# A change to a kernel

A Trainium2 kernel in raw Bass. Each change is traced through the code before it is run; then its result is given, and at the end why.

## The inputs

From the reference program:

~~~python
kernel_name = 'mk_prb_d1_jaxref_r4_6a2564'
_drawn_inputs = setup_inputs
def setup_inputs(seed: int=0):
    np.random.seed(seed)
    _w = jnp.asarray
    def _L0_attn_setup():
        import jax, jax.numpy as jnp
        import numpy as np
        B, T, D = (2, 512, 256)
        H, W = (16, 64)
        HD = D // H
        key = jax.random.key(seed)
        ks = jax.random.split(key, 5)
        s = 0.02
        return {'x': jax.random.normal(ks[0], (B, T, D), dtype=jnp.float32), 'Wqkv': jax.random.normal(ks[1], (3 * D, D), dtype=jnp.float32) * s, 'bqkv': jax.random.normal(ks[2], (3 * D,), dtype=jnp.float32) * s, 'Wo': jax.random.normal(ks[3], (D, D), dtype=jnp.float32) * s, 'bo': jax.random.normal(ks[4], (D,), dtype=jnp.float32) * s}
    _L0_attn_in = _L0_attn_setup()
    def _L0_ffn_setup():
        import jax, jax.numpy as jnp
        import numpy as np
        DIM = 256
        HIDDEN = 768
        SCALE = 1.0 / 127.0
        def _dequant(w_int, dtype):
            return w_int.astype(dtype) * jnp.asarray(SCALE, dtype)
        key = jax.random.key(seed)
        k_x, k_g, k_u, k_d = jax.random.split(key, 4)
        x = jax.random.normal(k_x, (4, 512, DIM), dtype=jnp.float32)
        w_gate = jax.random.randint(k_g, (HIDDEN, DIM), -127, 128, dtype=jnp.int32)
        w_up = jax.random.randint(k_u, (HIDDEN, DIM), -127, 128, dtype=jnp.int32)
        w_down = jax.random.randint(k_d, (DIM, HIDDEN), -127, 128, dtype=jnp.int32)
        return {'x': x, 'w_gate': w_gate, 'w_up': w_up, 'w_down': w_down}
    _L0_ffn_in = _L0_ffn_setup()
    _d = {'L0_attn_x': _L0_attn_in['x'], 'L0_attn_Wqkv': _L0_attn_in['Wqkv'], 'L0_attn_bqkv': _L0_attn_in['bqkv'], 'L0_attn_Wo': _L0_attn_in['Wo'], 'L0_attn_bo': _L0_attn_in['bo'], 'L0_ffn_w_gate': _L0_ffn_in['w_gate'], 'L0_ffn_w_up': _L0_ffn_in['w_up'], 'L0_ffn_w_down': _L0_ffn_in['w_down']}
    _x0 = _d['L0_attn_x']
    _d['L0_attn_x'] = jax.random.normal(jax.random.fold_in(jax.random.key(seed), 1), (1, 4096, 256), dtype=_x0.dtype)
    del _x0
    return _d
def setup_inputs(seed=0):
    import zlib
    import numpy as np
    out = dict(_drawn_inputs(seed))
    spreads = {}
    factors = {'L0_attn_Wqkv': 64.0, 'L0_attn_bqkv': 64.0, 'L0_attn_Wo': 64.0, 'L0_attn_bo': 64.0}
    for name, (base, spread) in spreads.items():
        noise = np.random.default_rng([zlib.crc32(name.encode()), seed]).standard_normal(out[name].shape)
        drawn = base * np.exp(spread * noise) if base else spread * noise
        out[name] = jnp.asarray(drawn.astype(out[name].dtype))
    for name, factor in factors.items():
        out[name] = (out[name] * factor).astype(out[name].dtype)
    return out
~~~

## The kernel

This version passes the check below. Parts that the changes do not touch are left out, as marked.

~~~python
from contextlib import ExitStack
import numpy as np
import concourse.bass as bass
from concourse import mybir
ALU = mybir.AluOpType
ACT = mybir.ActivationFunctionType
AX = mybir.AxisListType
F32 = mybir.dt.float32
F32R = mybir.dt.float32r
BF16 = mybir.dt.bfloat16
I32 = mybir.dt.int32
P = 128
T, D, HID = 4096, 256, 768
H, HD, W = 16, 16, 64
CH = 256
NC = T // CH
TPC = CH // P
KT = D // P
HT = HID // P
NQ = 4
QH = H // NQ
ROWS = 6 * HD + 1
VALID = 6 * HD
AUG = 112
SELR = W + 3 * H
NEG = -1.0e38
EPS = 1e-5
QSCALE = 1.0 / float(np.sqrt(HD))
WSCALE = 1.0 / 127.0
VW = HD + 1
PRODUCTS = ((0, 0), (0, 1), (0, 2), (1, 0), (1, 1), (2, 0))
GROUPS = ((0, 3, 0), (3, 2, 1), (5, 1, 2))
WQKV, WO, WG = 0, KT * 6, KT * 6 + KT * 2
WU = WG + KT * HT
WD = WU + KT * HT
NBLK = WD + HT * 2
def head_of(g):
    return 8 * (g % 2) + g // 2
def window_mask():
    r, s = np.arange(W)[:, None], np.arange(2 * W)[None, :]
    outside = ((s < W) & (s <= r)) | ((s >= W) & (s - W > r))
    return np.where(outside, NEG, 0.0).astype(np.float32)
def shape_constants():
# ... lines 44 to 53 left out
    return {
# ... lines 55 to 57 left out
        "mask4": np.tile(mask[:, None, :], (1, QH, 1)).astype(bf),
# ... lines 59 to 61 left out
def layer_program(nc, x, Wqkv, bqkv, Wo, bo, w_gate, w_up, w_down,
# ... lines 63 to 68 left out
    scratch = nc.dram_tensor("qk_parts_dram", (2, 2, 3, P, 2 * CH), BF16, kind="Internal").ap()
    with ExitStack() as ctx:
        def sb(name, shape, dt):
            return ctx.enter_context(nc.sbuf_tensor(name, shape, dt))
        def sem(name):
            return ctx.enter_context(nc.semaphore(name))
        def bank(name, dt=F32, n=512):
            return ctx.enter_context(nc.psum_tensor(name, [P, n], dt))
# ... lines 77 to 79 left out
        ps_d = [bank(f"ps_d{i}") for i in range(2)]
# ... lines 81 to 109 left out
        xT_hi = sb("xT_hi", [P, 2, KT, CH], F32R)
        xT_lo = sb("xT_lo", [P, 2, KT, CH], F32R)
# ... lines 112 to 114 left out
        v_f = sb("v_f", [P, TPC * D], F32)
# ... lines 116 to 140 left out
        def pairs(ap):
            return ap.bitcast(F32)
# ... lines 143 to 146 left out
        NAUG = len(aug_fills)
        fills = [(v_win[W:P, 1, 1, :, 1, :, 0:HD], 0.0)]
        fills += [(v_win[:, b, j, part, :, :, HD:VW], (1.0, 0.0)[part]) for part in range(2) for b in range(2) for j in range(TPC)]
        NSET = len(first_fills) + len(fills)
# ... lines 151 to 171 left out
        s_xhi = sem("s_xhi")
        s_xlo = sem("s_xlo")
        s_xbo = sem("s_xbo")
        s_proj = sem("s_proj")
        s_qkf = sem("s_qkf")
# ... lines 177 to 180 left out
        s_vf = sem("s_vf")
# ... lines 182 to 199 left out
        s_gu = sem("s_gu")
        s_tanh = sem("s_tanh")
        s_gt = sem("s_gt")
        s_hf = sem("s_hf")
# ... lines 204 to 209 left out
        s_res = sem("s_res")
        s_done = [sem(f"s_done{i}") for i in range(2)]
        NCONST = 7
        QA, KA, VA = 16 * 3, 16 * 4, 16 * 3
        def wait(eng, s, count):
            if not isinstance(count, int) or count > 0:
                eng.wait_ge(s, count)
        def value(eng, count):
            if isinstance(count, int):
                return count
            register = eng.alloc_register(f"count{nc.next_id()}")
            eng.reg_mov(register, count)
            return eng.snap(register, min_val=0)
        def sweep(eng, step):
            step(0, 0)
            step(1, 1)
            with eng.Fori(1, NC // 2 - 1) as i:
                step(2 * i, 0)
                step(2 * i + 1, 1)
            step(NC - 2, 0)
            step(NC - 1, 1)
        def is_last(c, n=1):
            return isinstance(c, int) and c >= NC - n
        def is_first(c):
            return isinstance(c, int) and c == 0
        def hidden_bank(m):
            return 1 if m in (2, 3) else 0
        def slot_ahead(c, b, k):
            n = k + NQ + 1
            tile = TPC * c + n // NQ
            j = n // NQ
            if isinstance(c, int) and tile >= TPC * NC:
                return None
            return tile, j % TPC, (b if j < TPC else 1 - b), n % NQ
        max_cols_T = ps_s[1][:].bitcast(BF16)[0:SELR, 0:P]
        block = ctx.enter_context(nc.Block())
        @block.sync
        def _(sp):
# ... lines 248 to 273 left out
            def store_parts(c, b, which):
                split, aug = value(sp, 2 * c + which + 1), value(sp, (QA * c, KA * c - 16)[which])
                sp.wait_ge(s_qkmid, split)
                sp.wait_ge(s_qklo, split)
                wait(sp, (s_qaug, s_kaug)[which], aug)
                sp.dma_start(scratch[b, which].rearrange("a p n -> p a n"), qk_parts[:, which]).then_inc(s_store[which], 16)
# ... lines 280 to 298 left out
            def step(c, b):
                c0, c1 = value(sp, c), value(sp, c + 1)
                if not is_last(c, 2):
                    sp.wait_ge(s_xbo, c1)
                    sp.wait_ge(s_xn, c1)
                    sp.dma_start(x_in[:, b], x_c[c + 2]).then_inc(s_xin[b], 16)
                if not is_last(c):
                    lay_out_qk(c + 1, 1 - b)
                    lay_out_v(c + 1, 1 - b)
                if not is_first(c):
                    sp.wait_ge(s_res, c0)
                    sp.dma_start(out_c[c - 1], out_rows[:, 1 - b].rearrange("p (j d) -> p j d", j=TPC)) \
                        .then_inc(s_done[1 - b], 16)
                if not is_last(c, 2):
                    store_parts(c + 2, b, 0)
# ... lines 314 to 318 left out
            sweep(sp, step)
            sp.wait_ge(s_res, NC)
            sp.dma_start(out_c[NC - 1], out_rows[:, 1].rearrange("p (j d) -> p j d", j=TPC)).then_inc(s_done[1], 16)
            sp.wait_ge(s_done[0], 16 * (NC // 2))
            sp.wait_ge(s_done[1], 16 * (NC // 2))
        @block.tensor
        def _(pe):
            def dense(dst, stat_hi, stat_lo, mov_hi, mov_lo, first, last):
                pairs = [(stat_hi, mov_hi), (stat_lo, mov_hi), (stat_hi, mov_lo)]
                pairs = [(a, m) for a, m in pairs if a is not None and m is not None]
                for n, (a, m) in enumerate(pairs):
                    mm = pe.matmul(dst, a, m, start=first and n == 0, stop=last and n == len(pairs) - 1,
                                   skip_group_check=True)
                return mm
            def weight_blocks():
                blocks = [(raw_qkv[:, o, k * P:(k + 1) * P], 0) for k in range(KT) for o in range(6)]
                blocks += [(raw_o[:, o, k * P:(k + 1) * P], 1) for k in range(KT) for o in range(2)]
                for n in range(2):
                    src = raw_f[:, n].rearrange("p (o d) -> p o d", o=HT)
                    blocks += [(src[:, o, k * P:(k + 1) * P], 2 + n) for k in range(KT) for o in range(HT)]
                src = raw_f[:, 2].rearrange("p (o d) -> p o d", o=2)
                blocks += [(src[:, o, k * P:(k + 1) * P], 4) for k in range(HT) for o in range(2)]
                return blocks
            blocks = weight_blocks()
            def transpose_weights(n):
                for i in range(4):
                    src, come = blocks[4 * n + i]
                    if come < 2:
                        pe.wait_ge(s_raw[come], 16)
                    else:
                        pe.wait_ge(s_int, come - 1)
                    dst = ps_d[n % 2][:, i * P:(i + 1) * P]
                    if 4 * n + i < 6 * KT and (4 * n + i) % 6 < 4:
                        dst = dst.rearrange("p (d h) -> p h d", d=HD)
                        src = src.rearrange("p (a n) -> p a n", a=1)
                    mm = pe.transpose(dst, src, identity[:])
                mm.then_inc(s_wT, 1)
            def transpose_x(c, bank=0):
                pe.wait_ge(s_xn, c + 1)
                for k in range(KT):
                    for j in range(TPC):
                        mm = pe.transpose(ps_d[bank][:, k * CH + j * P:k * CH + (j + 1) * P],
                                          xn[:, j, k * P:(k + 1) * P], identity[:])
                mm.then_inc(s_xT, 1)
            def project(c, b, q_or_k, bank):
                for m in range(2):
                    for k in range(KT):
                        blk = WQKV + k * 6 + 2 * q_or_k + m
                        mm = dense(ps_d[bank][:, m * CH:(m + 1) * CH], w_hi[:, blk], w_lo[:, blk],
                                   xT_hi[:, b, k], xT_lo[:, b, k], k == 0, k == KT - 1)
                mm.then_inc(s_proj, 1)
            def project_v(c, b):
                for j in range(TPC):
                    for k in range(KT):
                        blk = WQKV + k * 6 + 4
                        tok = slice(j * P, (j + 1) * P)
                        mm = dense(ps_d[0][:, j * D:(j + 1) * D], xT_hi[:, b, k, tok], xT_lo[:, b, k, tok],
                                   w_hi[:, blk:blk + 2].rearrange("p a n -> p (a n)"),
                                   w_lo[:, blk:blk + 2].rearrange("p a n -> p (a n)"), k == 0, k == KT - 1)
                mm.then_inc(s_proj, 1)
            def transpose_y(c):
                pe.wait_ge(s_y, 4 * (c + 1))
                for k in range(KT):
                    for j in range(TPC):
                        mm = pe.transpose(ps_d[1][:, k * CH + j * P:k * CH + (j + 1) * P],
                                          y[:, j, k * P:(k + 1) * P], identity[:])
                mm.then_inc(s_yT, 1)
            def output(c, b, j, exact):
                dst = ps_d[1][:, j * D:(j + 1) * D]
                for k in range(KT):
                    tok = slice(k * CH + j * P, k * CH + (j + 1) * P)
                    blk = WO + k * 2
                    dense(dst, yT_hi[:, tok], yT_lo[:, tok],
                          w_hi[:, blk:blk + 2].rearrange("p a n -> p (a n)"),
                          w_lo[:, blk:blk + 2].rearrange("p a n -> p (a n)"), k == 0, False)
                for k in range(HT):
                    blk = WD + k * 2
                    tok = slice(j * P, (j + 1) * P)
                    mm = dense(dst, h_hi[:, b, k, tok], h_lo[:, b, k, tok],
                               w_hi[:, blk:blk + 2].rearrange("p a n -> p (a n)"),
                               None if exact else w_lo[:, blk:blk + 2].rearrange("p a n -> p (a n)"),
                               False, k == HT - 1)
                if j == TPC - 1:
                    mm.then_inc(s_out, 1)
            def gate_up(c, b, m, exact):
                for n, first in enumerate((WG, WU)):
                    for k in range(KT):
                        blk = first + k * HT + m
                        mm = dense(ps_d[hidden_bank(m)][:, n * CH:(n + 1) * CH], w_hi[:, blk],
                                   None if exact else w_lo[:, blk], xT_hi[:, b, k], xT_lo[:, b, k],
                                   k == 0, k == KT - 1)
                mm.then_inc(s_gu, 1)
            def scores_by_query(t, j, b, u):
                n = NQ * t + u
                wait(pe, s_max, n - 1)
                pe.matmul(ps_s[u % 2][:], pair_eye[:], mask_quad[:], start=True, stop=False, skip_group_check=True)
                for i in range(QH):
                    g = QH * u + i
                    for half in range(2):
                        tok = j * P + half * W
                        mm = pe.matmul(ps_s[u % 2][half * W:(half + 1) * W, i * P:(i + 1) * P],
                                       q_aug[b][0:ROWS, g // 2, g % 2, tok:tok + W],
                                       k_aug[b][0:ROWS, g // 2, g % 2, tok:tok + P],
                                       start=False, stop=(i == QH - 1), skip_group_check=True)
                mm.then_inc(s_s, 1)
            def transpose_max(t):
                pe.wait_ge(s_nm, 5 * (t + 1))
                pe.transpose(max_cols_T, max_cols[:], identity_b[:]).then_inc(s_mT, 1)
            def scores_by_key(t, j, b, u):
                n = NQ * t + u
                wait(pe, s_exp, n - 1)
                for i in range(QH):
# ... lines 431 to 433 left out
                    for half in range(2):
                        tok = j * P + half * W
                        mm = pe.matmul(ps_t[u % 2][:, i * P + half * W:i * P + (half + 1) * W],
                                       k_aug[b][0:ROWS, g // 2, g % 2, tok:tok + P],
                                       q_aug[b][0:ROWS, g // 2, g % 2, tok:tok + W],
                                       start=False, stop=True, skip_group_check=True)
                mm.then_inc(s_t, 1)
            def weighted_v(t, j, b, u):
                n = NQ * t + u
                pe.wait_ge(s_phi, n + 1)
                pe.wait_ge(s_plo, n + 1)
                wait(pe, s_y, 2 * t - 1 + u // 2)
                dst = ps_y[u // 2]
                for i in range(QH):
                    g = QH * u + i
                    col = (g % 8) * 2 * VW
                    o = dst[:, col:col + 2 * VW].rearrange("p (a v) -> p a v", a=2)
                    hi, lo = p_hi[:, u % 2, i * P:(i + 1) * P], p_lo[:, u % 2, i * P:(i + 1) * P]
                    v_hi, v_lo = v_win[:, b, j, 0, :, head_of(g)], v_win[:, b, j, 1, :, head_of(g)]
                    pe.matmul(o, hi, v_hi, start=True, stop=False, skip_group_check=True)
                    pe.matmul(o, hi, v_lo, start=False, stop=False, skip_group_check=True)
                    mm = pe.matmul(o, lo, v_hi, start=False, stop=True, skip_group_check=True)
                mm.then_inc(s_pv, 1)
            def fillers(c, b, k, exact):
                nb = 1 - b
                if k == 0:
                    if not is_last(c):
                        pe.wait_ge(s_hf, HT * c + 2)
                        project_v(c + 1, nb)
                elif k == 1:
                    pe.wait_ge(s_hf, HT * c + 3)
                    gate_up(c, b, 3, exact)
                elif k == 2:
                    if not is_last(c):
                        pe.wait_ge(s_vf, c + 2)
                    gate_up(c, b, 4, exact)
                    if not is_first(c):
                        pe.wait_ge(s_hf, HT * c + 4)
                        transpose_y(c - 1)
                elif k == 3:
                    transpose_max(TPC * c + 1)
                    pe.wait_ge(s_hf, HT * c + 5)
                    gate_up(c, b, 5, exact)
                    if not is_first(c):
                        pe.wait_ge(s_yhi, c)
                        pe.wait_ge(s_ylo, c)
                        pe.wait_ge(s_hhi, HT * c)
                        pe.wait_ge(s_hlo, HT * c)
                        output(c - 1, nb, 0, exact)
                elif k == 4:
                    if not is_last(c, 2):
                        pe.wait_ge(s_hf, HT * c + 6)
                        transpose_x(c + 2)
                    if not is_first(c):
                        output(c - 1, nb, 1, exact)
                elif k == 5 and not is_last(c):
                    if not is_last(c, 2):
                        if is_first(c):
                            pe.wait_ge(s_hf, 4)
                        else:
                            pe.wait_ge(s_res, c)
                        pe.wait_ge(s_xhi, c + 3)
                        pe.wait_ge(s_xlo, c + 3)
                        project(c + 2, b, 0, bank=1)
                    else:
                        pe.wait_ge(s_hf, HT * c + 6)
                    gate_up(c + 1, nb, 0, exact)
                elif k == 6 and not is_last(c):
                    if not is_last(c, 2):
                        pe.wait_ge(s_qkf, 4 * c + 10)
                        project(c + 2, b, 1, bank=1)
                    pe.wait_ge(s_hf, HT * c + 7)
                    gate_up(c + 1, nb, 1, exact)
                elif k == 7 and not is_last(c):
                    transpose_max(TPC * c + 2)
                    if not is_last(c, 2):
                        pe.wait_ge(s_qkf, 4 * c + 12)
                    else:
                        pe.wait_ge(s_res, c)
                    gate_up(c + 1, nb, 2, exact)
            def step(c, b, exact):
                for k in range(TPC * NQ):
                    j, u = k // NQ, k % NQ
                    t = TPC * c + j
                    ahead = slot_ahead(c, b, k)
                    if u == 0:
                        pe.wait_ge(s_mrow, t + 1)
                    if ahead is not None:
                        if k == NQ - 1:
                            pe.wait_ge(s_qaug, QA * (c + 2))
                            pe.wait_ge(s_kaug, KA * (c + 2) - 16)
                        scores_by_query(*ahead)
                    scores_by_key(t, j, b, u)
                    fillers(c, b, k, exact)
                    if k == 1:
                        pe.wait_ge(s_vwin, VA * (c + 1))
                    if k > 0:
                        before = k - 1
                        weighted_v(TPC * c + before // NQ, before // NQ, b, before % NQ)
                    elif not is_first(c):
                        weighted_v(t - 1, 1, 1 - b, NQ - 1)
            def all_steps(exact):
                gate_up(0, 0, 0, exact)
                pe.wait_ge(s_hf, 1)
                gate_up(0, 0, 1, exact)
                gate_up(0, 0, 2, exact)
                sweep(pe, lambda c, b: step(c, b, exact))
                weighted_v(2 * NC - 1, 1, 1, NQ - 1)
                pe.wait_ge(s_hf, HT * NC)
                transpose_y(NC - 1)
                pe.wait_ge(s_yhi, NC)
                pe.wait_ge(s_ylo, NC)
                pe.wait_ge(s_hhi, HT * NC)
                pe.wait_ge(s_hlo, HT * NC)
                for j in range(TPC):
                    output(NC - 1, 1, j, exact)
            pe.wait_ge(s_ident, 16)
            for n in range(3):
# ... lines 552 to 555 left out
            pe.transpose(ps_t[1][:, 0:4], bqk_rows_dh[:], identity[0:4, 0:4]).then_inc(s_bqT, 1)
            pe.wait_ge(s_wlo, 2)
            transpose_x(0, bank=1)
            pe.wait_ge(s_xhi, 1)
            pe.wait_ge(s_xlo, 1)
            pe.wait_ge(s_wlo, 3)
            project(0, 0, 0, bank=0)
            project(0, 0, 1, bank=1)
            pe.wait_ge(s_qkf, 2)
            project_v(0, 0)
            pe.wait_ge(s_qkf, 4)
            transpose_weights(3)
            pe.wait_ge(s_wlo, 4)
            transpose_x(1, bank=1)
            pe.wait_ge(s_vf, 1)
            pe.wait_ge(s_xhi, 2)
            pe.wait_ge(s_xlo, 2)
            project(1, 1, 0, bank=0)
            project(1, 1, 1, bank=1)
            for n in range(4, NBLK // 4):
                if n == 4:
                    pe.wait_ge(s_qkf, 6)
                elif n == 5:
                    pe.wait_ge(s_qkf, 8)
                pe.wait_ge(s_wlo, n - 1)
                transpose_weights(n)
            pe.wait_ge(s_const, 16 * NCONST)
            pe.wait_ge(s_qaug, QA)
            pe.wait_ge(s_kaug, KA - 16)
            pe.wait_ge(s_augset, NAUG)
            for u in range(NQ):
# ... lines 587 to 601 left out
        def _(act):
            def f32(ap):
                return ap.bitcast(F32)
            def normalise(c, b):
                act.wait_ge(s_ln, 4 * (c + 1))
                wait(act, s_xT, c)
                for j in range(TPC):
                    ins = act.activation(xn[:, j], x_in[:, b, j], ACT.Identity, scale=rstd[:, j:j + 1], bias=shift[:, j:j + 1])
                ins.then_inc(s_xn, 1)
            def x_high(c, b, bank=0):
                act.wait_ge(s_xT, c + 1)
                wait(act, s_gu, HT * (c - 1))
                act.activation(xT_hi[:, b].rearrange("p k t -> p (k t)"), ps_d[bank][:], ACT.Copy).then_inc(s_xhi, 1)
            def qk_out(c, which, bank):
                act.wait_ge(s_proj, 3 * c + which + 1)
                wait(act, s_qklo, 2 * (c - 1) + which + 1)
                wait(act, s_store[which], 16 * c)
                for dst, signal in ((qk_parts[:, which, 0], s_qkhi), (qk_f[:, which], s_qkf)):
                    for m in range(2):
                        bias = bq_scaled[:, m:m + 1] if which == 0 else bqk[:, 2 + m:3 + m]
                        act.activation(dst[:, m * CH:(m + 1) * CH], ps_d[bank][:, m * CH:(m + 1) * CH],
                                       ACT.Identity, bias=bias, scale=(QSCALE, 1.0)[which]).then_inc(signal, 1)
            def y_high(c):
                act.wait_ge(s_yT, c + 1)
                wait(act, s_out, c)
                act.activation(yT_hi[:], ps_d[1][:], ACT.Copy).then_inc(s_yhi, 1)
            def exponentials(t, u):
                n = NQ * t + u
                act.wait_ge(s_t, n + 1)
                wait(act, s_plo, n - 1)
                act.activation(p_f[:, u % 2], ps_t[u % 2][:], ACT.Exp).then_inc(s_exp, 1)
            def p_high(t, u):
                n = NQ * t + u
                act.wait_ge(s_exp, n + 1)
                wait(act, s_pv, n - 1)
                act.activation(p_hi[:, u % 2], p_f[:, u % 2], ACT.Copy).then_inc(s_phi, 1)
            def gate_tanh(c, m):
                act.wait_ge(s_gu, HT * c + m + 1)
                wait(act, s_gt, HT * c + m - 1)
                src = ps_d[hidden_bank(m)]
                act.activation(tanh_g[:, m % 2], src[:, 0:CH], ACT.Tanh, scale=0.5 * WSCALE).then_inc(s_tanh, 1)
            def h_high(c, b, m):
                act.wait_ge(s_hf, HT * c + m + 1)
                wait(act, s_out, c - 1)
                act.activation(h_hi[:, b, m], h_f[:, m % 2], ACT.Copy).then_inc(s_hhi, 1)
            def max_out(t, j):
                act.wait_ge(s_mT, t + 1)
                wait(act, s_t, NQ * (t - 1))
                act.activation(max_rows[:, j], max_cols_T, ACT.Copy).then_inc(s_mrow, 1)
            def step(c, b):
                nb = 1 - b
                for k in range(TPC * NQ):
                    j, u = k // NQ, k % NQ
                    t = TPC * c + j
                    exponentials(t, u)
                    if u == NQ - 1 and not (is_last(c) and j == 1):
                        max_out(t + 1, 1 - j)
                    p_high(t, u)
                    if k in (0, 2, 3, 4):
                        h_high(c, b, (2, None, 3, 4, 5)[k])
                    elif k >= 6 and not is_last(c):
                        h_high(c + 1, nb, k - 6)
                    if 1 <= k < 4:
                        gate_tanh(c, k + 2)
                    if k == 2 and not is_first(c):
                        y_high(c - 1)
                    elif k == 3 and not is_last(c, 2):
                        normalise(c + 2, b)
                    elif k == 4 and not is_last(c, 2):
                        x_high(c + 2, b)
                    elif k == 5 and not is_last(c, 2):
                        qk_out(c + 2, 0, bank=1)
                    elif k == 6 and not is_last(c, 2):
                        qk_out(c + 2, 1, bank=1)
                    if k >= 5 and not is_last(c):
                        gate_tanh(c + 1, k - 5)
            def weights_high(n):
                act.wait_ge(s_wT, n + 1)
                act.activation(w_hi[:, 4 * n:4 * n + 4].rearrange("p a n -> p (a n)"), ps_d[n % 2][:],
                               ACT.Copy).then_inc(s_whi, 1)
            normalise(0, 0)
            act.wait_ge(s_bqin, 16)
            act.activation(bqk_rows_dh[:].rearrange("m (d h) -> m d h", d=HD), bqk_in[:].rearrange("m (h d) -> m d h", d=HD),
                           ACT.Copy).then_inc(s_bqr, 1)
            for n in range(3):
# ... lines 687 to 691 left out
            act.wait_ge(s_bq, 2)
            qk_out(0, 0, bank=0)
            qk_out(0, 1, bank=1)
            weights_high(3)
            normalise(1, 1)
            x_high(1, 1, bank=1)
            qk_out(1, 0, bank=0)
            qk_out(1, 1, bank=1)
            for n in range(4, NBLK // 4):
                weights_high(n)
# ... lines 702 to 713 left out
        def _(dve):
            def f32(ap):
                return ap.bitcast(F32)
            def moments(c, b):
                dve.wait_ge(s_xin[b], 16 * ((c - b) // 2 + 1) if isinstance(c, int) else 8 * (c - b) + 16)
                wait(dve, s_ln, 4 * c)
                for j in range(TPC):
                    ins = dve.bn_stats(stats[:, j], x_in[:, b, j])
                ins.then_inc(s_stats, 1)
            def mean_and_variance(c):
                for j in range(TPC):
                    ins = dve.bn_aggr(meanvar[:, j], stats[:, j])
                ins.then_inc(s_mv, 1)
            def x_low(c, b, bank=0):
                dve.wait_ge(s_xhi, c + 1)
                dve.tensor_tensor(xT_lo[:, b].rearrange("p k t -> p (k t)"), ps_d[bank][:],
                                  f32(xT_hi[:, b].rearrange("p k t -> p (k t)")), ALU.subtract).then_inc(s_xlo, 1)
            def qk_middle(c, which):
                dve.wait_ge(s_qkr, 2 * c + which + 1)
                dve.tensor_copy(qk_parts[:, which, 1], qk_f[:, which]).then_inc(s_qkmid, 1)
            def v_out(c):
                dve.wait_ge(s_proj, 3 * c + 3)
                if is_first(c):
                    dve.wait_ge(s_const, 16 * NCONST)
                wait(dve, s_vlo, c)
                dve.tensor_tensor(v_f[:].rearrange("p (j n) -> p j n", j=TPC), ps_d[0][:].rearrange("p (j n) -> p j n", j=TPC),
                                  bv[:].rearrange("p (a n) -> p a n", a=1).to_broadcast([P, TPC, D]), ALU.add).then_inc(s_vf, 1)
            def v_high(c, b):
                dve.wait_ge(s_vf, c + 1)
                wait(dve, s_pv, 8 * (c - 1))
                wait(dve, s_vwin, VA * c)
                dve.tensor_copy(v_win[:, b, :, 0, 1, :, 0:HD], v_f[:].rearrange("p (j h d) -> p j h d", j=TPC, h=H)).then_inc(s_vhi, 1)
            def y_low(c):
                dve.wait_ge(s_yhi, c + 1)
                dve.tensor_tensor(yT_lo[:], ps_d[1][:], f32(yT_hi[:]), ALU.subtract).then_inc(s_ylo, 1)
            def residual(c, b):
                dve.wait_ge(s_out, c + 1)
                dve.wait_ge(s_xbo, c + 1)
                wait(dve, s_done[b], 16 * ((c - b) // 2) if isinstance(c, int) else 8 * (c - b))
                dve.tensor_tensor(out_rows[:, b], ps_d[1][:], x_bo[:, b].rearrange("p j d -> p (j d)"), ALU.add).then_inc(s_res, 1)
            def maxima(t, j, u):
                n = NQ * t + u
                dve.wait_ge(s_s, n + 1)
                if u == 0:
                    wait(dve, s_nm, 5 * (t - 1))
                dve.tensor_reduce(row_max[:, j, QH * u:QH * u + QH], ps_s[u % 2][:].rearrange("p (h s) -> p h s", h=QH),
                                  AX.X, ALU.max).then_inc(s_max, 1)
            def p_low(t, u):
                n = NQ * t + u
                dve.wait_ge(s_phi, n + 1)
                dve.tensor_tensor(p_lo[:, u % 2], p_f[:, u % 2], p_hi[:, u % 2], ALU.subtract).then_inc(s_plo, 1)
            def hidden(c, m):
                dve.wait_ge(s_tanh, HT * c + m + 1)
                src = ps_d[hidden_bank(m)]
                dve.scalar_tensor_tensor(tanh_g[:, m % 2], tanh_g[:, m % 2], 1.0, src[:, 0:CH], ALU.add, ALU.mult).then_inc(s_gt, 1)
                dve.wait_ge(s_gt, HT * c + m + 1)
                wait(dve, s_hhi, HT * c + m - 1)
                wait(dve, s_hlo, HT * c + m - 1)
                dve.scalar_tensor_tensor(h_f[:, m % 2], tanh_g[:, m % 2], 0.5 * WSCALE ** 3, src[:, CH:2 * CH],
                                         ALU.mult, ALU.mult).then_inc(s_hf, 1)
            def normalise_y(c, t, j, n8):
                dve.wait_ge(s_pv, NQ * t + 2 * n8 + 2)
                if n8 == 0 and j == 0:
                    wait(dve, s_yT, c)
                v = ps_y[n8][:, 0:8 * 2 * VW].rearrange("p (h m a v) -> p h m a v", h=4, m=2, a=2)
                for half in range(2):
                    rows = slice(half * W, (half + 1) * W)
                    ins = dve.reciprocal(recip[rows, n8].rearrange("p (h m) -> p h m", m=2), v[rows, :, :, half, HD])
                ins.then_inc(s_rec, 1)
                dve.wait_ge(s_rec, 2 * t + n8 + 1)
                for half in range(2):
                    rows = slice(half * W, (half + 1) * W)
                    dst = y[rows, j].rearrange("p (m h d) -> p h m d", m=2, h=8)[:, 4 * n8:4 * n8 + 4]
                    r = recip[rows, n8].rearrange("p (h m a) -> p h m a", m=2, a=1).to_broadcast([W, 4, 2, HD])
                    ins = dve.tensor_tensor(dst, v[rows, :, :, half, 0:HD], r, ALU.mult)
                ins.then_inc(s_y, 1)
            def step(c, b):
                nb = 1 - b
                for k in range(TPC * NQ):
                    j, u = k // NQ, k % NQ
                    t = TPC * c + j
                    if k > 0:
                        p_low(TPC * c + (k - 1) // NQ, (k - 1) % NQ)
                    elif not is_first(c):
                        p_low(t - 1, NQ - 1)
                    ahead = slot_ahead(c, b, k)
                    if ahead is not None:
                        maxima(ahead[0], ahead[1], ahead[3])
                    if k == 1 and not is_first(c):
                        normalise_y(c - 1, t - 1, 1, 1)
                    elif k in (3, 7):
                        normalise_y(c, t, j, 0)
                    elif k == 5:
                        normalise_y(c, t - 1, 0, 1)
                    if k == 0:
                        if not is_last(c):
                            v_out(c + 1)
                        if not is_last(c, 2):
                            moments(c + 2, b)
                    elif k == 1:
                        if not is_last(c, 2):
                            dve.wait_ge(s_stats, c + 3)
                        hidden(c, 3)
                        if not is_last(c, 2):
                            mean_and_variance(c + 2)
                        if not is_last(c):
                            v_high(c + 1, nb)
                    elif k == 2:
                        hidden(c, 4)
                        if not is_first(c):
                            y_low(c - 1)
                    elif k == 3:
                        hidden(c, 5)
                    elif k == 4:
                        if not is_last(c, 2):
                            x_low(c + 2, b)
                        if not is_first(c):
                            residual(c - 1, nb)
                    elif k >= 6 and not is_last(c, 2):
                        qk_middle(c + 2, k - 6)
                    if k >= 5 and not is_last(c):
                        hidden(c + 1, k - 5)
            def weights_low(n):
                dve.wait_ge(s_whi, n + 1)
                span = slice(4 * n, 4 * n + 4)
                dve.tensor_tensor(w_lo[:, span].rearrange("p a n -> p (a n)"), ps_d[n % 2][:],
                                  f32(w_hi[:, span].rearrange("p a n -> p (a n)")), ALU.subtract).then_inc(s_wlo, 1)
            moments(0, 0)
            dve.wait_ge(s_stats, 1)
            mean_and_variance(0)
            for n in range(3):
                weights_low(n)
            x_low(0, 0, bank=1)
            moments(1, 1)
            qk_middle(0, 0)
            dve.wait_ge(s_stats, 2)
            qk_middle(0, 1)
            mean_and_variance(1)
            weights_low(3)
            dve.wait_ge(s_set, NSET)
            v_out(0)
            v_high(0, 0)
            x_low(1, 1, bank=1)
            for which in range(2):
                qk_middle(1, which)
            for n in range(3):
                dve.wait_ge(s_raw[2 + n], 16)
                dve.tensor_copy(raw_f[:, n], raw_i[:, n]).then_inc(s_int, 1)
            for n in range(4, NBLK // 4):
                weights_low(n)
            for u in range(NQ):
                maxima(0, 0, u)
            maxima(1, 1, 0)
            dve.wait_ge(s_restps, 1)
            dve.tensor_copy(rest_total[:], ps_t[0][0:1, 0:1]).then_inc(s_rest, 1)
            hidden(0, 0)
            hidden(0, 1)
            hidden(0, 2)
            sweep(dve, step)
            p_low(2 * NC - 1, NQ - 1)
            normalise_y(NC - 1, 2 * NC - 1, 1, 1)
            y_low(NC - 1)
            residual(NC - 1, 1)
        @block.gpsimd
        def _(pool):
            def scale_and_shift(c, b):
                pool.wait_ge(s_mv, c + 1)
                wait(pool, s_xn, c)
                pool.tensor_tensor(var_eps[:], meanvar[:, :, 1], eps[:], ALU.add).then_inc(s_ln, 1)
                pool.tensor_tensor(neg_mean[:], meanvar[:, :, 0], minus_one[:, 0:TPC], ALU.mult).then_inc(s_ln, 1)
                pool.wait_ge(s_ln, 4 * c + 2)
                pool.tensor_tensor(rstd[:], var_eps[:], minus_half[:], ALU.pow).then_inc(s_ln, 1)
                pool.wait_ge(s_ln, 4 * c + 3)
                pool.tensor_tensor(shift[:], neg_mean[:], rstd[:], ALU.mult).then_inc(s_ln, 1)
            def qk_rest(c, which):
                pool.wait_ge(s_qkhi, 4 * c + 2 * which + 2)
                pool.wait_ge(s_qkf, 4 * c + 2 * which + 2)
                pool.tensor_tensor(qk_f[:, which], qk_f[:, which], qk_parts[:, which, 0], ALU.subtract).then_inc(s_qkr, 1)
            def qk_low(c, which):
                pool.wait_ge(s_qkmid, 2 * c + which + 1)
                pool.tensor_tensor(qk_parts[:, which, 2], qk_f[:, which], qk_parts[:, which, 1], ALU.subtract).then_inc(s_qklo, 1)
            def v_low(c, b):
                pool.wait_ge(s_vhi, c + 1)
                pool.tensor_tensor(v_win[:, b, :, 1, 1, :, 0:HD], v_f[:].rearrange("p (j h d) -> p j h d", j=TPC, h=H),
                                   v_win[:, b, :, 0, 1, :, 0:HD], ALU.subtract).then_inc(s_vlo, 1)
            def add_bo(c, b):
                pool.wait_ge(s_xin[b], 16 * ((c - b) // 2 + 1) if isinstance(c, int) else 8 * (c - b) + 16)
                wait(pool, s_res, c - 1)
                pool.tensor_tensor(x_bo[:, b], x_in[:, b],
                                   bo_rows[:].rearrange("p (a n) -> p a n", a=1).to_broadcast([P, TPC, D]), ALU.add).then_inc(s_xbo, 1)
            def h_low(c, b, m):
                pool.wait_ge(s_hhi, HT * c + m + 1)
                pool.tensor_tensor(h_lo[:, b, m], h_f[:, m % 2], h_hi[:, b, m].bitcast(F32), ALU.subtract).then_inc(s_hlo, 1)
            def max_parts(t, j):
                base = 5 * t
                pool.wait_ge(s_max, NQ * (t + 1))
                wait(pool, s_mT, t)
                parts = [max_cols[:, W + H * n:W + H * (n + 1)] for n in range(3)]
                pool.tensor_tensor(neg_max[:], row_max[:, j], minus_one[:], ALU.mult).then_inc(s_nm, 1)
                pool.tensor_tensor(parts[0], row_max[:, j], minus_one[:], ALU.mult).then_inc(s_nm, 1)
                pool.wait_ge(s_nm, base + 2)
                pool.tensor_tensor(neg_max_rest[:], neg_max[:], parts[0], ALU.subtract).then_inc(s_nm, 1)
                pool.wait_ge(s_nm, base + 3)
                pool.tensor_tensor(parts[1], neg_max_rest[:], one[:], ALU.mult).then_inc(s_nm, 1)
                pool.wait_ge(s_nm, base + 4)
                pool.tensor_tensor(parts[2], neg_max_rest[:], parts[1], ALU.subtract).then_inc(s_nm, 1)
            def step(c, b):
                h_low(c, b, 2)
                if not is_last(c, 2):
                    scale_and_shift(c + 2, b)
                max_parts(TPC * c + 1, 1)
                h_low(c, b, 3)
                if not is_last(c):
                    v_low(c + 1, 1 - b)
                h_low(c, b, 4)
                h_low(c, b, 5)
                if not is_last(c):
                    add_bo(c + 1, 1 - b)
                if not is_last(c, 2):
                    qk_rest(c + 2, 0)
                if not is_last(c):
                    max_parts(TPC * c + 2, 0)
                    if not is_last(c, 2):
                        qk_low(c + 2, 0)
                        qk_rest(c + 2, 1)
                    h_low(c + 1, 1 - b, 0)
                    if not is_last(c, 2):
                        qk_low(c + 2, 1)
                    h_low(c + 1, 1 - b, 1)
            def fill(n, tile, first_value):
                wait(pool, s_set, n)
                pool.memset(tile, first_value).then_inc(s_set, 1)
            for n, (tile, first_value) in enumerate(first_fills):
                fill(n, tile, first_value)
            pool.wait_ge(s_set, len(first_fills))
            scale_and_shift(0, 0)
            pool.wait_ge(s_ln, 4)
# ... lines 951 to 956 left out
            pool.wait_ge(s_augset, 4)
            qk_rest(0, 0)
            qk_rest(0, 1)
            qk_low(0, 0)
            qk_low(0, 1)
            scale_and_shift(1, 1)
            v_low(0, 0)
# ... lines 964 to 978 left out
_INS = ["L0_attn_x", "L0_attn_Wqkv", "L0_attn_bqkv", "L0_attn_Wo", "L0_attn_bo",
        "L0_ffn_w_gate", "L0_ffn_w_up", "L0_ffn_w_down"]
def kernel(**inputs):
# ... lines 982 to 986 left out
    for name, a in named.items():
        arrays[f"in_{name}"] = a
        args.append(nc.dram_tensor(f"in_{name}", a.shape, mybir.dt.from_np(a.dtype), kind="ExternalInput").ap())
    out = nc.dram_tensor("out_rows_dram", (1, T, D), F32, kind="ExternalOutput").ap()
# ... lines 991 to 994 left out
~~~

## The check

Each version is built for the chip and then run in the instruction-level simulator with its race detector on. The run must end, and the outputs must be finite and agree with the reference within bounds. A version can fail by a data race, a semaphore race, a deadlock, NaN or inf, wrong values, a read of memory that it has not written, or a refusal by the build. The simulator fills memory that was never written with NaN and refuses most reads of bytes that still belong to an earlier tile.

## Change 1, to the kernel above

~~~diff
--- before.py
+++ after.py
@@ -233,7 +233,7 @@
         def is_first(c):
             return isinstance(c, int) and c == 0
         def hidden_bank(m):
-            return 1 if m in (2, 3) else 0
+            return 1 if m in (1, 3) else 0
         def slot_ahead(c, b, k):
             n = k + NQ + 1
             tile = TPC * c + n // NQ
@@ -367,12 +367,12 @@
                         mm = dense(ps_d[bank][:, m * CH:(m + 1) * CH], w_hi[:, blk], w_lo[:, blk],
                                    xT_hi[:, b, k], xT_lo[:, b, k], k == 0, k == KT - 1)
                 mm.then_inc(s_proj, 1)
-            def project_v(c, b):
+            def project_v(c, b, bank=1):
                 for j in range(TPC):
                     for k in range(KT):
                         blk = WQKV + k * 6 + 4
                         tok = slice(j * P, (j + 1) * P)
-                        mm = dense(ps_d[0][:, j * D:(j + 1) * D], xT_hi[:, b, k, tok], xT_lo[:, b, k, tok],
+                        mm = dense(ps_d[bank][:, j * D:(j + 1) * D], xT_hi[:, b, k, tok], xT_lo[:, b, k, tok],
                                    w_hi[:, blk:blk + 2].rearrange("p a n -> p (a n)"),
                                    w_lo[:, blk:blk + 2].rearrange("p a n -> p (a n)"), k == 0, k == KT - 1)
                 mm.then_inc(s_proj, 1)
@@ -457,60 +457,62 @@
             def fillers(c, b, k, exact):
                 nb = 1 - b
                 if k == 0:
-                    if not is_last(c):
+                    if is_first(c) or is_last(c):
                         pe.wait_ge(s_hf, HT * c + 2)
-                        project_v(c + 1, nb)
+                    else:
+                        pe.wait_ge(s_vf, c + 2)
+                    gate_up(c, b, 3, exact)
                 elif k == 1:
                     pe.wait_ge(s_hf, HT * c + 3)
-                    gate_up(c, b, 3, exact)
+                    gate_up(c, b, 4, exact)
                 elif k == 2:
-                    if not is_last(c):
-                        pe.wait_ge(s_vf, c + 2)
-                    gate_up(c, b, 4, exact)
                     if not is_first(c):
                         pe.wait_ge(s_hf, HT * c + 4)
                         transpose_y(c - 1)
+                    pe.wait_ge(s_hf, HT * c + 5)
+                    gate_up(c, b, 5, exact)
                 elif k == 3:
                     transpose_max(TPC * c + 1)
-                    pe.wait_ge(s_hf, HT * c + 5)
-                    gate_up(c, b, 5, exact)
                     if not is_first(c):
                         pe.wait_ge(s_yhi, c)
                         pe.wait_ge(s_ylo, c)
                         pe.wait_ge(s_hhi, HT * c)
                         pe.wait_ge(s_hlo, HT * c)
                         output(c - 1, nb, 0, exact)
-                elif k == 4:
                     if not is_last(c, 2):
                         pe.wait_ge(s_hf, HT * c + 6)
                         transpose_x(c + 2)
+                elif k == 4:
                     if not is_first(c):
                         output(c - 1, nb, 1, exact)
+                    if not is_last(c, 2):
+                        pe.wait_ge(s_xhi, c + 3)
+                        pe.wait_ge(s_xlo, c + 3)
+                        project(c + 2, b, 0, bank=0)
                 elif k == 5 and not is_last(c):
                     if not is_last(c, 2):
                         if is_first(c):
                             pe.wait_ge(s_hf, 4)
                         else:
                             pe.wait_ge(s_res, c)
-                        pe.wait_ge(s_xhi, c + 3)
-                        pe.wait_ge(s_xlo, c + 3)
-                        project(c + 2, b, 0, bank=1)
+                        project(c + 2, b, 1, bank=1)
+                        pe.wait_ge(s_qkf, 4 * c + 10)
                     else:
                         pe.wait_ge(s_hf, HT * c + 6)
                     gate_up(c + 1, nb, 0, exact)
                 elif k == 6 and not is_last(c):
                     if not is_last(c, 2):
-                        pe.wait_ge(s_qkf, 4 * c + 10)
-                        project(c + 2, b, 1, bank=1)
-                    pe.wait_ge(s_hf, HT * c + 7)
+                        pe.wait_ge(s_qkf, 4 * c + 12)
+                    else:
+                        pe.wait_ge(s_res, c)
                     gate_up(c + 1, nb, 1, exact)
                 elif k == 7 and not is_last(c):
                     transpose_max(TPC * c + 2)
+                    pe.wait_ge(s_hf, HT * c + 7)
+                    gate_up(c + 1, nb, 2, exact)
                     if not is_last(c, 2):
-                        pe.wait_ge(s_qkf, 4 * c + 12)
-                    else:
-                        pe.wait_ge(s_res, c)
-                    gate_up(c + 1, nb, 2, exact)
+                        pe.wait_ge(s_hf, HT * c + 8)
+                        project_v(c + 2, b)
             def step(c, b, exact):
                 for k in range(TPC * NQ):
                     j, u = k // NQ, k % NQ
@@ -534,8 +536,8 @@
                         weighted_v(t - 1, 1, 1 - b, NQ - 1)
             def all_steps(exact):
                 gate_up(0, 0, 0, exact)
+                gate_up(0, 0, 1, exact)
                 pe.wait_ge(s_hf, 1)
-                gate_up(0, 0, 1, exact)
                 gate_up(0, 0, 2, exact)
                 sweep(pe, lambda c, b: step(c, b, exact))
                 weighted_v(2 * NC - 1, 1, 1, NQ - 1)
@@ -562,7 +564,7 @@
             project(0, 0, 0, bank=0)
             project(0, 0, 1, bank=1)
             pe.wait_ge(s_qkf, 2)
-            project_v(0, 0)
+            project_v(0, 0, bank=0)
             pe.wait_ge(s_qkf, 4)
             transpose_weights(3)
             pe.wait_ge(s_wlo, 4)
@@ -572,9 +574,11 @@
             pe.wait_ge(s_xlo, 2)
             project(1, 1, 0, bank=0)
             project(1, 1, 1, bank=1)
+            pe.wait_ge(s_qkf, 6)
+            project_v(1, 1, bank=0)
             for n in range(4, NBLK // 4):
                 if n == 4:
-                    pe.wait_ge(s_qkf, 6)
+                    pe.wait_ge(s_vf, 2)
                 elif n == 5:
                     pe.wait_ge(s_qkf, 8)
                 pe.wait_ge(s_wlo, n - 1)
@@ -657,24 +661,22 @@
                     if u == NQ - 1 and not (is_last(c) and j == 1):
                         max_out(t + 1, 1 - j)
                     p_high(t, u)
-                    if k in (0, 2, 3, 4):
-                        h_high(c, b, (2, None, 3, 4, 5)[k])
+                    if k < 4:
+                        h_high(c, b, k + 2)
                     elif k >= 6 and not is_last(c):
                         h_high(c + 1, nb, k - 6)
-                    if 1 <= k < 4:
-                        gate_tanh(c, k + 2)
                     if k == 2 and not is_first(c):
                         y_high(c - 1)
+                    elif k in (4, 5) and not is_last(c, 2):
+                        qk_out(c + 2, k - 4, bank=k - 4)
+                    if k < 3:
+                        gate_tanh(c, k + 3)
+                    elif k >= 5 and not is_last(c):
+                        gate_tanh(c + 1, k - 5)
+                    if k == 2 and not is_last(c, 2):
+                        normalise(c + 2, b)
                     elif k == 3 and not is_last(c, 2):
-                        normalise(c + 2, b)
-                    elif k == 4 and not is_last(c, 2):
                         x_high(c + 2, b)
-                    elif k == 5 and not is_last(c, 2):
-                        qk_out(c + 2, 0, bank=1)
-                    elif k == 6 and not is_last(c, 2):
-                        qk_out(c + 2, 1, bank=1)
-                    if k >= 5 and not is_last(c):
-                        gate_tanh(c + 1, k - 5)
             def weights_high(n):
                 act.wait_ge(s_wT, n + 1)
                 act.activation(w_hi[:, 4 * n:4 * n + 4].rearrange("p a n -> p (a n)"), ps_d[n % 2][:],
@@ -731,12 +733,12 @@
             def qk_middle(c, which):
                 dve.wait_ge(s_qkr, 2 * c + which + 1)
                 dve.tensor_copy(qk_parts[:, which, 1], qk_f[:, which]).then_inc(s_qkmid, 1)
-            def v_out(c):
+            def v_out(c, bank=1):
                 dve.wait_ge(s_proj, 3 * c + 3)
                 if is_first(c):
                     dve.wait_ge(s_const, 16 * NCONST)
                 wait(dve, s_vlo, c)
-                dve.tensor_tensor(v_f[:].rearrange("p (j n) -> p j n", j=TPC), ps_d[0][:].rearrange("p (j n) -> p j n", j=TPC),
+                dve.tensor_tensor(v_f[:].rearrange("p (j n) -> p j n", j=TPC), ps_d[bank][:].rearrange("p (j n) -> p j n", j=TPC),
                                   bv[:].rearrange("p (a n) -> p a n", a=1).to_broadcast([P, TPC, D]), ALU.add).then_inc(s_vf, 1)
             def v_high(c, b):
                 dve.wait_ge(s_vf, c + 1)
@@ -806,33 +808,31 @@
                     elif k == 5:
                         normalise_y(c, t - 1, 0, 1)
                     if k == 0:
-                        if not is_last(c):
-                            v_out(c + 1)
+                        hidden(c, 3)
                         if not is_last(c, 2):
                             moments(c + 2, b)
                     elif k == 1:
                         if not is_last(c, 2):
                             dve.wait_ge(s_stats, c + 3)
-                        hidden(c, 3)
+                        hidden(c, 4)
                         if not is_last(c, 2):
                             mean_and_variance(c + 2)
                         if not is_last(c):
                             v_high(c + 1, nb)
                     elif k == 2:
-                        hidden(c, 4)
                         if not is_first(c):
                             y_low(c - 1)
-                    elif k == 3:
                         hidden(c, 5)
-                    elif k == 4:
-                        if not is_last(c, 2):
-                            x_low(c + 2, b)
-                        if not is_first(c):
-                            residual(c - 1, nb)
-                    elif k >= 6 and not is_last(c, 2):
-                        qk_middle(c + 2, k - 6)
-                    if k >= 5 and not is_last(c):
+                    elif k == 3 and not is_last(c, 2):
+                        x_low(c + 2, b)
+                    elif k == 4 and not is_first(c):
+                        residual(c - 1, nb)
+                    elif k >= 5 and not is_last(c):
                         hidden(c + 1, k - 5)
+                    if k in (5, 6) and not is_last(c, 2):
+                        qk_middle(c + 2, k - 5)
+                    elif k == 7 and not is_last(c, 2):
+                        v_out(c + 2)
             def weights_low(n):
                 dve.wait_ge(s_whi, n + 1)
                 span = slice(4 * n, 4 * n + 4)
@@ -851,11 +851,12 @@
             mean_and_variance(1)
             weights_low(3)
             dve.wait_ge(s_set, NSET)
-            v_out(0)
+            v_out(0, bank=0)
             v_high(0, 0)
             x_low(1, 1, bank=1)
             for which in range(2):
                 qk_middle(1, which)
+            v_out(1, bank=0)
             for n in range(3):
                 dve.wait_ge(s_raw[2 + n], 16)
                 dve.tensor_copy(raw_f[:, n], raw_i[:, n]).then_inc(s_int, 1)
@@ -927,18 +928,19 @@
                     v_low(c + 1, 1 - b)
                 h_low(c, b, 4)
                 h_low(c, b, 5)
+                if not is_last(c, 2):
+                    qk_rest(c + 2, 0)
                 if not is_last(c):
                     add_bo(c + 1, 1 - b)
                 if not is_last(c, 2):
-                    qk_rest(c + 2, 0)
+                    qk_low(c + 2, 0)
+                    qk_rest(c + 2, 1)
                 if not is_last(c):
                     max_parts(TPC * c + 2, 0)
-                    if not is_last(c, 2):
-                        qk_low(c + 2, 0)
-                        qk_rest(c + 2, 1)
+                if not is_last(c, 2):
+                    qk_low(c + 2, 1)
+                if not is_last(c):
                     h_low(c + 1, 1 - b, 0)
-                    if not is_last(c, 2):
-                        qk_low(c + 2, 1)
                     h_low(c + 1, 1 - b, 1)
             def fill(n, tile, first_value):
                 wait(pool, s_set, n)
~~~

### Trace

1. The diff, in order.
   - `hidden_bank`: m=1 moves to `ps_d[1]` and m=2 to `ps_d[0]`; m=3 stays in bank 1, and 0, 4, 5 in bank 0.
   - `project_v` and `v_out` gain a bank argument, default 1.
   - `fillers` is re-timed: gate_up 3/4/5 at k=0/1/2, transpose_x at k=3, q projection into bank 0 at k=4, k projection into bank 1 at k=5, project_v(c+2) at k=7.
   - `all_steps`: the `s_hf` wait moves behind gate_up(0,1).
   - PE and DVE prologues gain project_v(1) and v_out(1) in bank 0; the n==4 wait becomes `s_vf` 2.
   - ACT, DVE and Pool `step` bodies are reordered to match.

2. Bank 0 in a middle step (c=4, HT=6).
   - k=1: `pe.wait_ge(s_hf, HT * c + 3)` = 27, so hidden(4,2), the last bank-0 reader, is done; gate_up 4 follows.
   - k=2: the wait for 29 covers hidden(4,4); gate_up 5 follows.
   - k=3: the wait for 30 covers hidden(4,5); transpose_x(6) follows.
   - k=4: `s_xhi` 7 and `s_xlo` 7 cover both readers of that transpose; project(6,0) follows.
   - k=5: `s_qkf` 4·4+10=26 is chunk 6's second q increment (24+2). In `qk_out` the qk_parts reads come before the qk_f reads on the strict-FIFO ACT queue. gate_up(5,0) follows.
   - k=7: `s_hf` 31 covers hidden(5,0); gate_up(5,2) follows. The next step's k=1 wait, 33, covers that one.

3. Bank 1, same step.
   - k=0: `s_vf` 6 means v_out(5) has read the project_v(5) result; gate_up 3 follows.
   - k=2: `s_hf` 28 covers hidden(4,3); transpose_y(3) follows.
   - k=3: `s_yhi` 4 and `s_ylo` 4 cover both readers; output(3) halves run at k=3 and k=4 with no other bank-1 group between them.
   - k=5: `s_res` 4 covers residual(3); project(6,1) follows.
   - k=6: `s_qkf` 28 covers the k drain; gate_up(5,1) follows.
   - k=7: `s_hf` 32 covers hidden(5,1); project_v(6) follows, whose v_out gives `s_vf` 7, awaited at k=0 of step 5.
   Reader pairs are ordered too: hidden waits `s_tanh`, x_low `s_xhi`, y_low `s_yhi`. ACT and DVE therefore never read one bank's result together, the collision the Trainium skill's PSUM page warns of.

4. Edges, NC=16.
   - c=0, k=0: `s_hf` 2 covers hidden(0,1) in bank 1. At k=5 `s_hf` 4 covers hidden(0,3), as no output ran.
   - c=1: project_v(2) ran in step 0, so `s_vf` 3 is right.
   - c=14: no q/k projection. k=5 waits `s_hf` 90 for hidden(14,5) in bank 0; k=6 waits `s_res` 14 for bank 1. `s_vf` 16 at k=0 is met, since v_out covers 0, 1 and then 2..15 from steps 0..13.
   - c=15: `s_vf` 17 would never come, but `is_last(c)` selects `s_hf` 92, which is hidden(15,1).
   - The Fori covers c=2..13, where symbolic c takes the middle path correctly; 13 still makes project_v(15).

5. Is `tanh_g` overwritten while hidden's second instruction reads it? `s_gt` counts only the first instruction, but a proof comes through `s_gu`. For m=3, gate_up(c,3) follows on PE the k=7 wait `HT * (c-1) + 8` = 6c+2, or that explicit wait at either end: hidden(c,1) is complete. For m=4 and 5 PE has passed 6c+3 and 6c+5. For the next chunk's m=0 and 1 it has passed 6c+6, and for m=2 it has passed 6c+7. In the start code gate_up(0,2) follows `s_hf` 1. No slot is overwritten early.

6. xT reuse. x_high(c+2) overwrites `xT_hi[:, b]` after `s_gu` HT·(c+1), which is gate_up(c,5), now issued at k=2 ahead of transpose_x. project_v(c) read that slot in step c-2, earlier in PE's in-order stream. x_low follows `s_xhi`. The new project_v(c+2) read comes after the k=4 waits on both parts.

7. `v_f` now gets chunk c+2 at DVE k=7. `wait(dve, s_vlo, c)` with argument c+2 demands v_low(c+1), issued by Pool in step c after v_high(c+1) at DVE k=1. v_low also follows v_high through `s_vhi`, so both readers are finished. v_high(c+2) reads it in the next step after `s_vf` c+3.

8. Prologue. project_v(1,1,bank=0) follows `s_qkf` 6, so qk_out(1,0) has drained bank 0; `s_vf` 2 then precedes transpose_weights(4) in bank 0. Bank 1's n=5 still waits `s_qkf` 8. v_out(1) needs `s_vlo` 1, from the printed v_low(0,0). Its `s_proj` target 6 is the sixth projection; bv was awaited by v_out(0). The raw-weight conversions come after v_out(1), but PE needs them only after `s_vf` 2, so no cycle arises.

9. gate_up(0,1) now enters bank 1 without an `s_hf` wait. The last weight block there is n=11, in bank 0 it is n=12. The waits at the start of the main PE part are left out. The passing gate_up(0,0) writes bank 0 after weights_low(12), and it reads w blocks besides; weights_low(11) precedes that on the DVE queue. The printed `rest_total` copy also comes after both. Which hidden line guards it cannot be quoted; the new access asks for nothing later than the old one did.

10. Deadlock around k=0..4. hidden(c,3) needs h_low(c,1), the end of Pool's previous step. hidden(c,4) needs h_low(c,2), first in Pool's step, ahead of scale_and_shift, which waits for mean_and_variance after hidden(c,4). hidden(c,5) needs h_low(c,3), behind max_parts(2c+1). That needs the u=3 maximum, which DVE issues at k=2 before hidden. y_high at ACT k=2 needs transpose_y, which PE issues before gate_up 5, agreeing with ACT's y_high before tanh 5. Output at k=3 precedes transpose_x; its yhi and ylo are produced at k=2.

11. Deadlock around k=5..7. Pool runs qk_rest 0, add_bo, qk_low 0, qk_rest 1, max_parts(2c+2), qk_low 1, h_low 0, h_low 1. qk_middle 0 needs only qk_rest 0; qk_middle 1 needs qk_rest 1, which is ahead of max_parts. max_parts needs the maximum at k=6, issued before hidden and qk_middle 1. hidden(c+1,1) needs h_low(c,5), already passed. hidden(c+1,2) needs h_low(c+1,0), after qk_low 1. v_out(c+2) is last on DVE, and PE's project_v waits only for hidden(c+1,1). ACT's qk_out at k=4 waits the prior chunk's qk_low and store, both from step c-1. The left-out layout functions are not judged.

12. Weighing: no count or bank hand-over is broken, operands remain the same kinds, and no space grows. The riskiest access is gate_up(c,3) into bank 1 at k=0, closed by `pe.wait_ge(s_vf, c + 2)` with its edge branch; next is step 9's unseen guard. A pass is expected.

Verdict before the run: it passes the check (chance of passing: 91 in 100).

### Result

The version passed the check.

## Why change 1 passed

A near version failed with a data race:

~~~text
PsumBankConflict: PSUM bank conflict (core 0): PE WRITE(ps_d1) and the earlier Activation READ(ps_d1) both use PSUM bank 7, partitions 0-31, and nothing orders them: the earlier instruction is Activation instruction #43 and engine PE is only synchronized with Activation instructions through #41.
Prior Instruction I-6558 : ACT Activation wait:S[s_gu]>=2 out=[dt.float32@tanh_g_set+256:[[512, 128], [1, 256]]] in=[dt.float32@ps_d1_set:[[512, 128], [1, 256]], 0, 0.003937007874015748, 0] func=ActivationFunctionType.Tanh  update:S[s_tanh]++1
[cut]
~~~

From that version to this one:

~~~diff
--- before.py
+++ after.py
@@ -458,8 +458,8 @@
                 nb = 1 - b
                 if k == 0:
-                    if not is_last(c):
+                    if is_first(c) or is_last(c):
+                        pe.wait_ge(s_hf, HT * c + 2)
+                    else:
                         pe.wait_ge(s_vf, c + 2)
-                    else:
-                        pe.wait_ge(s_hf, HT * c + 2)
                     gate_up(c, b, 3, exact)
                 elif k == 1:
~~~

The easiest break is bank 1 at k=0, where `gate_up(c, b, 3, exact)` overwrites what the last bank-1 user left.

In steps 1 to 14 that user is `project_v(c + 1)` from the previous step's k=7, so `pe.wait_ge(s_vf, c + 2)` is the right count. Step 0 follows no such projection: PE's last bank-1 write is `gate_up(0, 0, 1, exact)`, read by `gate_tanh(0, 1)` and `hidden(0, 1)`. `is_first(c)` therefore selects `s_hf` 2. `hidden(0, 1)` waits `s_tanh` 2 before raising `s_hf` to 2, so both readers are covered. Step 15 takes the same branch with 92, because `s_vf` stops at 16.

The near version took the `s_vf` branch at c=0 as well. Its count 2 had already been awaited in the prologue (`if n == 4: pe.wait_ge(s_vf, 2)`), so it ordered nothing new. The message names an Activation Tanh with `S[s_gu]>=2` reading `ps_d1` into the second half of `tanh_g`: `gate_tanh(0, 1)`. The PE writer is not named; likely it is `gate_up(0, 0, 3)`.

The rule that nothing-ordered accesses of two engines to the same partitions of one bank conflict comes from the message, and the Trainium skill's PSUM page states the same hazard on hardware.

The trace in hindsight. The forecast was right. Step 4 decided it with "`s_hf` 2 covers hidden(0,1) in bank 1", the edge the near version lacked; step 3 supplied the steady-state hand-over and step 12 ranked this access as riskiest.

One slip: step 6 says project_v(c) read the slot "in step c-2", which holds from c=2; for c=0 and 1 the reads are in the prologue, still earlier on PE, so its conclusion stands. Step 11's "both from step c-1" likewise holds only from c=1; at c=0 the prior chunk's work comes before the steps. The other counts recompute correctly.

Step 9 rested on left-out lines: the guard before the first bank-1 write, now that `gate_up(0, 0, 1, exact)` precedes `pe.wait_ge(s_hf, 1)`. The pass settles that for the simulator only. Step 11 left the layout functions unjudged; the run ended without deadlock. No chip run is shown.

To carry over. When work is moved a step earlier and the steady-state wait for a PSUM bank is re-aimed at it, check at the first and last trips who used the bank last: a count already met in the prologue orders none of the readers that came after it.
